# A change to a kernel

A Trainium2 kernel in raw Bass. Each change is traced through the code before it is run; then its result is given, and at the end why.

## The inputs

From the reference program:

~~~python
kernel_name = 'mk_macaron_d1_jaxref_r8_aa1f4d'
~~~

The reference program's inputs, by name, type and shape:

~~~text
L0_attn_x: float32 [4, 512, 256]
L0_attn_W_in: float32 [256, 256]
L0_attn_W_out: float32 [256, 256]
L0_attn_log_A: float32 [32, 8]
L0_attn_W_dt: float32 [32, 256]
L0_attn_b_dt: float32 [32]
L0_ffn_gate_w: float32 [16, 256]
L0_ffn_gate_b: float32 [16]
L0_ffn_w1_shared: float32 [256, 176]
L0_ffn_w2_shared: float32 [176, 256]
L0_ffn_w3_shared: float32 [256, 176]
L0_ffn_w1_routed: float32 [16, 256, 176]
L0_ffn_w2_routed: float32 [16, 176, 256]
L0_ffn_w3_routed: float32 [16, 256, 176]
~~~

## The kernel

This version passes the check below. Parts that the changes do not touch are left out, as marked.

~~~python
import concourse.bass as bass
from concourse import mybir
from contextlib import ExitStack
import numpy as np
B, T, D = 4, 512, 256
H = 176
NE, TOPK = 16, 4
HEADS = 32
P = 128
N = B * T
NT = N // P
DC = D // P
HC = H // 2
HB = H - P
HD = P + 64
NSLOT_MAX = (N * TOPK + NE * (P - 1)) // P
UN = 4
NS = NSLOT_MAX
NT_TE = -(-NS // UN) * UN
STEPS = NT + NS
LAG_X, LAG_H, LAG_E, LAG_T, LAG_Y = 0, 2, 1, 4, 6
PE_UN = 2 * UN
NHD, NHA = 4, 2
PHASE_HIGHS = {9: (4, 0), 11: (4, 1), 13: (5, 0), 14: (5, 1)}
DVE_UP = (0, 1)
POOL_UP = tuple(e for e in range(NE) if e not in DVE_UP)
LAG_HID = 5
NG = NT // 4
# ... lines 29 to 45 stand in the diff
CHAIN_HIGHS = {1: (6, 7, 8, 9), 5: (10,), 8: (11,)}
PICK_HIGHS = {0: 12, 2: 13, 4: 14, 6: 15}
LATE_AFTER = (6, 8, 10, 12)
ROUTED = ((0, NT - 3), (NT - 3, NT))
LAST_SILU = NT - 4
X_GROUPS = ((0, 4), (4, 8), (8, NT))
EPS = 1e-5
ROUND = float(2 ** 23 * P)
W13 = DC * 2 * H
W2C = 2 * D
WE = W13 + W2C
GS = 2 * H + NE
WSH = DC * GS + W2C
MT = 2
CHUNKS = [(t, t + MT) for t in range(0, NT - MT, MT)] + [(t, t + 1) for t in range(NT - MT, NT)]
NMC = len(CHUNKS)
POOL_CHUNKS = 3
NEXT = [(0, NT - MT), (NT - MT, NT)]
M_LAG = 4
MAMBA_E = 12
# ... lines 66 to 73 left out
def build(nc, x_d, w13r_d, w2r_d, w13s_d, w2s_d, wm_d, cst_d, hcst_d, out_d):
# ... lines 75 to 81 left out
    with ctx:
        def sb(name, shape, dt=f32):
            return ctx.enter_context(nc.sbuf_tensor(name, shape, dt))
        def sem(name):
            return ctx.enter_context(nc.semaphore(name))
        xn_dram = nc.dram_tensor("xn_scratch", (N, D), f32, kind="Internal").ap()
        sh_dram = nc.dram_tensor("shared_scratch", (N, D), f32, kind="Internal").ap()
        hid_dram = nc.dram_tensor("shared_hidden", (N, H), f32, kind="Internal").ap()
        ys_dram = nc.dram_tensor("ys_scratch", (NS * P, D), f32, kind="Internal").ap()
        w_base = -(-nc.sbuf_base // 32) * 32
        w_routed = sb("w_routed", [P, NE, 2, WE], f32r)
        w_shared = sb("w_shared", [P, 2, WSH], f32r)
        raw_routed = [nc.alloc_sbuf_tensor_at(f"raw_routed{g}", [P, 2, 2, WE], f32, offset=w_base + g * 4 * WE * 4)
                      for g in range(NE // 2)]
        raw_shared = nc.alloc_sbuf_tensor_at("raw_shared", [P, 2, WSH], f32, offset=w_base + NE * 2 * WE * 4)
        mroom = nc.alloc_sbuf_tensor_at("mamba_room", [P, (NE - MAMBA_E) * 2 * WE], f32, offset=w_base + MAMBA_E * 2 * WE * 4)
        stage = [sb("stage0", [P, WSH]), sb("stage1", [P, WE])]
        xres = sb("xres", [P, NT, D])
        r_base = -(-nc.sbuf_base // 32) * 32
        ring_r = sb("ring_r", [P, 2048], f32r)
        raw_ring = nc.alloc_sbuf_tensor_at("raw_ring", [P, 2048], f32, offset=r_base)
        ring_f = sb("ring_f", [P, 2048])
# ... lines 104 to 110 stand in the diff
        ring_h = ring_f[:, :].bitcast(f16)
        oh = ring_h[:, 2048:3072].rearrange("p (t k e) -> p t k e", t=NT, k=TOPK)
        prod = ring_f[:, 0:1024].rearrange("p (t k e) -> p t k e", t=NT, k=TOPK)
        pickA = [ring_h[:, b * 512:(b + 1) * 512].rearrange("p (k s) -> p k s", k=TOPK) for b in range(3)]
        picks = ([ring_h[:, 1536 + b * TOPK * NS:1536 + (b + 1) * TOPK * NS] for b in range(4)]
                 + [stage[0][:, 336 + b * TOPK * NS // 2:336 + (b + 1) * TOPK * NS // 2].bitcast(f16) for b in range(2)])
        pickA4, pickB4 = ([p.rearrange("p k s -> p (k s)").rearrange("p (s k) -> p s k", k=TOPK) for p in pickA],
                          [picks[b].rearrange("p (s k) -> p s k", k=TOPK) for b in (0, 2, 4)])
        pickB, pickS = ([picks[b].rearrange("p (k s) -> p k s", k=TOPK) for b in (h, h + 2, 4 + h)] for h in range(2))
        cst = sb("cst", [P, NCST])
        hcst = sb("hcst", [P, NHCST], f16)
        ident = cst[:, C_ID:C_ID + P]
        w2_shared = raw_shared[0:HC, 1, DC * GS:WSH]
# ... lines 124 to 127 left out
        lg = sb("lg", [P, NT, NE])
# ... lines 129 to 133 left out
        rstd = sb("rstd", [P, NT])
        nmr = sb("nmr", [P, NT])
        rt = [stage[0], stage[1]]
        si = sb("si", [P, NT * TOPK], i32)
        wk = sb("wk", [P, NT * TOPK])
        tokidx = sb("tokidx", [P, NS], i32)
        nega = sb("nega", [P, DC])
        hid_room = sb("hid_room", [P, 4 * H])
        hid += [hid_room[:, b * 2 * P:(b + 1) * 2 * P] for b in range(2)]
        r0 = lambda a, b: rt[0][:, a:b]
        r1 = lambda a, b: rt[1][:, a:b]
# ... lines 145 to 149 left out
        rawlg = r1(0, 256)
        by_expert = lambda a: a.rearrange("p (e t) -> p e t", e=NE)
        in_order = lambda a: a.rearrange("p (e t) -> p t e", e=NE)
        by_block = lambda a: a.rearrange("p (t e) -> p t e", e=NE)
        segments, rank = r1(0, 256), r1(0, 256)
        step_up, taken = ring_f[:, 0:256], ring_f[:, 0:256]
        whole_pad = ring_f[:, 0:NE * (NT + 1)].rearrange("p (e t) -> p e t", e=NE)
        counted, nth, waiting = ring_f[:, 272:528], ring_f[:, 272:528], ring_f[:, 0:256]
        current = ring_f[:, 528:528 + NE * NT + 1]
        teq = r1(1128, 1128 + NT_TE).bitcast(f16).rearrange("p (h s) -> p h s", h=2)
        m_w = [stage[0][:, 0:512], stage[0][:, 512:1024], stage[1][:, 0:512]]
        m_xT = [mroom[:, b * 512:(b + 1) * 512] for b in range(2)]
        m_xp = mroom[:, 1024:1536]
        m_xn = [mroom[:, 1536 + b * 512:2048 + b * 512].rearrange("p (t d) -> p t d", t=MT) for b in range(2)]
        m_y = [mroom[:, 2560 + b * 512:3072 + b * 512] for b in range(2)]
        early_rows = [r1(0, D), r1(D, 2 * D), r1(864, 864 + D), lg_room[:, 0:D],
                      raw_shared[:, 0, DC * GS:DC * GS + D], raw_shared[:, 0, DC * GS + D:WSH]]
        cg = [mroom[:, 3584 + b * TOPK * D:3584 + (b + 1) * TOPK * D].rearrange("p (k d) -> p k d", k=TOPK) for b in range(ROOMS)]
        shared_rows = [r0(b * D, (b + 1) * D) for b in range(4)]
        early_stats = r1(1120, 1168).rearrange("p (t s) -> p t s", s=6)
        early_mv = r1(1168, 1184).rearrange("p (t s) -> p t s", s=2)
        early_veps, early_tmp = r1(1184, 1192), r1(1192, 1200)
        cgl = [mroom[:, b * TOPK * D:(b + 1) * TOPK * D].rearrange("p (k d) -> p k d", k=TOPK) for b in range(NT - EARLY_TILES)]
        hidb = [r0(b * H, (b + 1) * H) for b in range(HID_AHEAD)]
        hidb += [mroom[:, 8 * TOPK * D + b * H:8 * TOPK * D + (b + 1) * H] for b in range(8)]
        xT4 = [[ring_r[:, (b * 2 + h) * 256:(b * 2 + h + 1) * 256] for h in range(2)] for b in range(4)]
        late = [w_routed[:, g, 0, :].bitcast(f32) for g in range(MAMBA_E, NE)]
        xn = [[late[(t // 4 + 2 * f) % 4][:, t % 4 * D:(t % 4 + 1) * D] for t in range(NT)] for f in range(2)]
        hidk = ([r1(256, 256 + H)] + [r1(512 + b * H, 512 + (b + 1) * H) for b in range(3)]
                + [r0(336 + b * H, 336 + (b + 1) * H) for b in range(4)]
                + [raw_shared[:, 0, DC * GS + b * H:DC * GS + (b + 1) * H] for b in range(2)]
                + [hid_room[:, b * H:(b + 1) * H] for b in range(4)]
                + [ring_f[:, 1536 + b * H:1536 + (b + 1) * H] for b in range(2)])
        m_t = [ring_f[:, b * 512:(b + 1) * 512] for b in range(2)]
        m_r = [ring_f[:, 1024 + b * 512:1024 + (b + 1) * 512] for b in range(2)]
        pb = [ctx.enter_context(nc.psum_tensor(f"bank{i}", [P, 512], f32)) for i in range(8)]
        p_hS, p_yS = [pb[0], pb[3]], [pb[1], pb[2], pb[4], pb[5]]
        p_hE, p_yE = [pb[4], pb[5], pb[7], pb[2]], [pb[6], pb[3]]
        q_xT, q_xp, q_z, q_y = [pb[3], pb[0]], [pb[4], pb[5], pb[2]], [pb[6], pb[1]], pb[7]
# ... lines 189 to 200 left out
        p_pre, p_tot, p_tok, p_te = (pb[0][:, 0:NT * NE], pb[0][:, NT * NE:2 * NT * NE], pb[1][:, 0:NS],
# ... lines 202 to 215 left out
        s_st = sem("shared_hidden_turned")
        s_hs = sem("shared_hidden_copied")
        s_sy = sem("shared_sums")
        s_sa = sem("shared_added")
        s_we = [sem(f"experts_loaded{i}") for i in range(MAMBA_E // 2)]
        s_wf = [sem(f"late_expert_loaded{i}") for i in range(NE - MAMBA_E)]
        s_wm = sem("mamba_loaded")
        s_shi = sem("shared_high")
        s_slo = sem("shared_low")
        s_whi = sem("weights_high")
        s_whd = sem("weights_high_by_dve")
        s_wla = sem("weights_low_up")
        s_wlo = sem("weights_low_down")
        s_ln = sem("variances_ready")
        s_sd = sem("deviation_ready")
# ... lines 231 to 237 stand in the diff
        s_h = sem("hidden_sums")
        s_lg = sem("logits_copied")
        s_a = sem("hidden_first")
        s_m = sem("hidden_product")
        s_s = sem("hidden_silu")
        s_ht = sem("hidden_transposed")
        s_hhi = sem("hT_high")
        s_hlo = sem("hT_low")
        s_y = sem("y_sums")
        s_yo = sem("y_out")
        s_yw = [sem(f"y_written{b}") for b in range(2)]
        s_sig = sem("sigmoid_ready")
        s_mem = sem("members_ready")
        s_cum = sem("counts_ready")
        s_pk = sem("picks_ready")
        s_pkb = sem("pick_tiles_ready")
        s_pka = sem("pick_slots_ready")
        s_pkd = sem("picks_used")
        s_te = sem("tile_ends_ready")
        s_ted = sem("tile_experts_summed")
        s_rt = sem("tile_experts_ready")
        s_ti = sem("token_indices_ready")
        s_cg = [sem(f"late_rows_gathered{b}") for b in range(ROOMS)]
        s_ct = [[sem(f"last_rows_gathered{b}_{q}") for q in range(TOPK)] for b in range(LATE - ROOMS)]
        s_sf = sem("shared_added_first")
        s_cd = sem("combined")
        s_er = [sem(f"early_row_fetched{r}") for r in range(ROWS)]
        s_ea = sem("early_added")
        s_wo = sem("mamba_out_loaded")
        s_dv = sem("dve_chain")
        s_fin = sem("layer_done")
        s_out = sem("out_written")
        m_s = {n: sem("m_" + n) for n in ("var2", "ln2", "r02", "scale2", "var", "ln", "r0", "scale", "xn", "xt", "xin", "xp", "xps", "z",
                                          "abs", "relu", "exp", "log", "sp", "a", "scan", "y", "res", "neg")}
        def tiles_of(k, ring):
            return -(-(NS - k) // ring)
        def highs(f, e):
            return e - NHD + 1 if f == 0 else NE - NHD + e - MAMBA_E + 1
        def combined_before(f, t):
            return TOPK * (f * LATE + max(0, t - EARLY_TILES))
        def combined_to(f, t):
            pair = t // 2
            if tile_by_tile(f, pair):
                return combined_before(f, t + 1)
            return combined_before(f, 2 * pair) + 2 * (TOPK - 1) + t % 2 + 1
        def gathered(f, t, q):
            i = t - EARLY_TILES
            return (s_cg[i], 16 * TOPK * (f + 1)) if i < ROOMS else (s_ct[i - ROOMS][q], 16 * (f + 1))
        def scaled(c):
            return 1 if c < 2 else 2 if c < 4 else c - 1
        def tiles_before(t):
            return min(NS, 4 * (t + 1) + NE - 1)
# ... lines 290 to 296 stand in the diff
            return f * -(-(EARLY - n % ROWS) // ROWS) + n // ROWS + 1
        def turned(n):
            return p_hE[2 + n % 2 if n < 4 else n % 4]
        def steps_in_picks(t):
            first = SH_ENDS + t * (SH_LAST - SH_ENDS) // NT
            return range(first, SH_ENDS + (t + 1) * (SH_LAST - SH_ENDS) // NT)
        def group(f):
            return 16 * 4 * (f + 1)
        def tile_by_tile(f, pair):
            return f == 1 or pair == NT // 2 - 1
        def tiles(c):
            return range(*CHUNKS[c])
        def part(c, q, u=None):
            w = P * len(tiles(c))
# ... lines 311 to 326 left out
        def pipeline(eng, count, stages, un=UN, looped=None):
            last = max(lag for lag, _ in stages)
# ... lines 329 to 339 left out
        def _(sp):
# ... lines 341 to 357 left out
            def xn_out(f, t):
                sp.wait_ge(s_xn, f * NT + t + 1)
                sp.dma_start(xn_dram[t * P:(t + 1) * P, :], xn[f][t]).then_inc(s_xw[t // 4], 16)
            def y_out(f, i, c):
                j = i * UN + c
                sp.wait_ge(s_yo, f * NS + j + 1)
                sp.dma_start(ys_dram[ds(j * P, P), :], yb[c % 2]).then_inc(s_yw[c % 2], 16)
            def hid_out(f, t):
                sp.wait_ge(s_m, f * STEPS + t + 1)
# ... lines 367 to 374 left out
            def hid_in(t):
                if t >= len(hidb):
                    sp.wait_ge(s_st, (t - len(hidb)) // 2 + 1)
# ... lines 378 to 380 left out
            for f in range(2):
# ... lines 382 to 395 left out
                for k in range(UN if f else 0):
# ... lines 397 to 415 left out
                with sp.Fori(1 if f else SHARED_BEHIND[-1] // UN, NS // UN) as i:
                    for k in range(UN):
                        y_out(f, i, k)
                for j in range(NS // UN * UN, NS):
                    y_out(f, 0, j)
                if f == 0:
                    sp.wait_ge(s_ea, EARLY)
# ... lines 423 to 426 left out
            for t in range(NT):
                sp.wait_ge(s_sa, t // 2 + 1)
                if t >= EARLY_TILES:
                    sp.wait_ge(s_cd, combined_to(1, t))
# ... lines 431 to 433 left out
        def _(pool):
            def low(e, rows, cols):
                return pool.tensor_tensor(w_routed[0:rows, e, 1, cols], raw_routed[e // 2][0:rows, e % 2, 1, cols],
                                          w_routed[0:rows, e, 0, cols].bitcast(f32), ALU.subtract)
# ... lines 438 to 443 left out
                if e in POOL_UP:
                    low(e, P, slice(0, W13)).then_inc(s_wlo, 1)
            def norm(f, t):
                for n, (first, _) in enumerate(X_GROUPS):
                    if f == 0 and t == first:
                        pool.wait_ge(s_nm, n + 1)
                if f == 1:
                    pool.wait_ge(m_s["scale2"], 1 if t < NEXT[0][1] else 2)
                    if t == 0:
                        pool.wait_ge(s_cd, combined_to(0, NT - 1))
                    if t == NT // 2:
                        pool.wait_ge(m_s["res"], NMC)
# ... lines 456 to 466 stand in the diff
                    for b in range(2):
# ... lines 468 to 475 stand in the diff
            def combine(f, t):
                for b in range(2):
                    pool.wait_ge(s_yw[b], written(f, b, tiles_before(t)))
                k = t - EARLY_TILES
                if f == 0:
                    if k >= ROOMS:
# ... lines 482 to 493 stand in the diff
                                            ).then_inc(gathered(f, t, q)[0], 16)
            def normalise(c):
                pool.wait_ge(m_s["scale"], scaled(c))
                pool.wait_ge(m_s["xt"], c - 1)
                for q, t in enumerate(tiles(c)):
                    last = pool.tensor_scalar(m_xn[c % 2][:, q, :], xres[:, t, :], rstd[:, t:t + 1], nmr[:, t:t + 1],
                                              ALU.mult, ALU.add)
                last.then_inc(m_s["xn"], 1)
            for f in range(2):
                for t in range(NT):
                    norm(f, t)
                for e in range(0 if f == 0 else MAMBA_E, NE):
                    low_expert(f, e)
                pool.wait_ge(s_ti, f + 1)
                for g in range(NG):
                    pool.wait_ge(s_xw[g], group(f))
                for j in range(NS):
                    gather(f, j)
                    for n in range(EARLY):
                        if early_after(n) == j:
                            fetch_early(f, n)
# ... lines 515 to 521 stand in the diff
                    normalise(c)
        @block.scalar
        def _(act):
            def table(n):
                act.add_instruction(mybir.InstLoadActFuncSet(
                    name=nc.get_next_instruction_name(), act_func_set_id=n, engine=mybir.EngineType.Activation))
            def high_up(f, e):
                if e < MAMBA_E:
                    act.wait_ge(s_we[e // 2], 32)
                else:
                    act.wait_ge(s_wf[e - MAMBA_E], 32 * (f + 1))
                    g = (e - MAMBA_E + 2 * f) % NG
                    act.wait_ge(s_xw[g], group(f))
                    act.wait_ge(s_xt, f * STEPS + 4 * g + 4)
# ... lines 536 to 545 left out
            def act_x(base):
                def stage(i, c):
                    n, b = base + i * UN + c, c % 2
                    act.wait_ge(s_xt, n + 1)
                    act.activation(xT[c % 4][0], p_xT[b][:, 0:DC * P], ACT.Copy).then_inc(s_xhi, 1)
                return stage
            def act_ht(f):
                def stage(i, c):
                    n, b = f * NS + i * UN + c, c % 2
                    act.wait_ge(s_ht, n + 1)
                    if f == 1 or not (isinstance(i, int) and c < 2):
                        act.wait_ge(s_y, n - 1)
                    act.activation(hT[b][0], p_hT[b][:, 0:2 * P], ACT.Copy).then_inc(s_hhi, 1)
                return stage
            def act_first(f, base):
                def stage(i, c):
                    n, b = i * UN + c, c % 2
# ... lines 563 to 565 left out
            def act_slot_out(f):
                def stage(i, c):
                    b = c % 2
                    act.wait_ge(s_y, f * NS + i * UN + c + 1)
                    if not (isinstance(i, int) and i * UN + c < 2):
                        act.wait_ge(s_yw[b], 16 * (f * tiles_of(b, 2) + i * (UN // 2) + c // 2))
                    act.activation(yb[b], p_y[b][:, 0:D], ACT.Copy).then_inc(s_yo, 1)
                return stage
            def early_root(g):
                tt = slice(*SCALED[g])
                act.wait_ge(m_s["var"], g + 1)
                act.activation(rstd[:, tt], early_veps[:, tt], ACT.Ln).then_inc(m_s["ln"], 1)
                act.wait_ge(m_s["ln"], g + 1)
                act.activation(rstd[:, tt], rstd[:, tt], ACT.Exp, scale=-0.5).then_inc(m_s["r0"], 1)
            def act_roots(f):
                def stage(i, c):
                    if f == 0 and isinstance(i, int) and c == TABLE_AFTER:
                        table(SET_LN_EXP)
                        early_root(0)
                return stage
            def act_silu(base):
                def stage(i, c):
                    act.wait_ge(s_m, base + i * UN + c + 1)
                    act.activation(hid[c % 4][:, 0:HD + HB], hid[c % 4][:, 0:HD + HB], ACT.Silu).then_inc(s_s, 1)
                return stage
            def xs_high(f, t):
                act.wait_ge(s_xt, f * STEPS + t + 1)
                if t >= 4:
                    act.wait_ge(s_h, f * STEPS + t - 3)
                act.activation(xT4[t % 4][0], p_xA[t % 4][:, 0:DC * P], ACT.Copy).then_inc(s_xhi, 1)
            def silu(f, t):
                act.wait_ge(s_h, f * STEPS + t + 1)
                act.activation(hidk[t], p_hA[t % 4][:, 0:H], ACT.Silu).then_inc(s_a, 1)
            def logits(f, t):
                act.wait_ge(s_h, f * STEPS + t + 1)
# ... lines 601 to 605 left out
            def copy_early(n):
# ... lines 607 to 609 left out
                act.activation(hTe[n % 3], turned(n)[0:HC, 0:2 * P], ACT.Copy).then_inc(s_eh, 1)
# ... lines 611 to 620 left out
            def copy_hidden(pair):
                act.wait_ge(s_st, pair + 1)
                if pair >= 4:
                    act.wait_ge(s_sy, pair - 3)
# ... lines 625 to 633 left out
            for f in range(2):
                base = f * STEPS
# ... lines 636 to 685 left out
                    for g in range(NG):
                        act.wait_ge(s_hw[g], group(0))
                else:
                    for b in range(4):
                        act.wait_ge(s_sw[b], 16 * (NT // 4))
                pipeline(act, NS, [(LAG_H + 1, act_first(f, base)), (LAG_T + 1, act_ht(f)), (LAG_X, act_x(base)),
                                   (LAG_H + 1, act_silu(base)), (LAG_Y + 1, act_slot_out(f)), (LAG_Y + 1, act_roots(f))],
                         looped=EARLY_FIRST)
                for pair in range(NT // 2 if f else 0):
                    copy_hidden(pair)
                if f == 0:
                    act.activation(nega[:, :], cst[:, C_MB:C_MB + DC], ACT.Exp).then_inc(m_s["neg"], 1)
                    act.wait_ge(m_s["neg"], 1)
                    act.activation(nega[:, :], nega[:, :], ACT.Copy, scale=-1.0).then_inc(m_s["neg"], 1)
                    act.wait_ge(m_s["neg"], 2)
                    def root(c):
                        if c == 1:
                            early_root(1)
                        if c < EARLY_TILES // MT:
                            return
                        tt = slice(*CHUNKS[c])
                        act.wait_ge(m_s["var"], scaled(c))
                        act.activation(rstd[:, tt], veps[:, tt], ACT.Ln).then_inc(m_s["ln"], 1)
                        act.wait_ge(m_s["ln"], scaled(c))
                        act.activation(rstd[:, tt], rstd[:, tt], ACT.Exp, scale=-0.5).then_inc(m_s["r0"], 1)
                    def next_root(g):
                        tt = slice(*NEXT[g])
                        act.wait_ge(m_s["var2"], g + 1)
                        act.activation(rstd[:, tt], veps[:, tt], ACT.Ln).then_inc(m_s["ln2"], 1)
                        act.wait_ge(m_s["ln2"], g + 1)
                        act.activation(rstd[:, tt], rstd[:, tt], ACT.Exp, scale=-0.5).then_inc(m_s["r02"], 1)
                    def normalise(c):
                        if c >= NMC - POOL_CHUNKS:
                            return
                        act.wait_ge(m_s["scale"], scaled(c))
                        if c >= 2:
                            act.wait_ge(m_s["xt"], c - 1)
# ... lines 723 to 726 left out
                    def x_in(c):
                        act.wait_ge(m_s["xt"], c + 1)
                        if c >= 2:
                            act.wait_ge(m_s["xp"], c - 1)
                        act.activation(m_xT[c % 2][:, whole(c)], q_xT[c % 2][:, whole(c)], ACT.Copy).then_inc(m_s["xin"], 1)
                    def xp_in(c):
                        act.wait_ge(m_s["xp"], c + 1)
# ... lines 734 to 736 left out
                    def logarithm(c):
                        b = c % 2
                        act.wait_ge(m_s["z"], c + 1)
                        if c == 1:
                            for k in range(2):
                                act.wait_ge(s_yw[k], 16 * tiles_of(k, 2))
# ... lines 743 to 763 left out
        def _(dve):
# ... lines 765 to 786 left out
            def dve_x(base):
                def stage(i, c):
                    b = c % 4
                    dve.wait_ge(s_xhi, base + i * UN + c + 1)
# ... lines 791 to 793 left out
            def dve_ht(f):
                def stage(i, c):
                    b = c % 2
                    dve.wait_ge(s_hhi, f * NS + i * UN + c + 1)
# ... lines 798 to 801 left out
            def dve_product(base):
                def stage(i, c):
                    b = c % 2
                    dve.wait_ge(s_a, base + i * UN + c + 1)
# ... lines 806 to 808 left out
            def xs_low(f, t):
                dve.wait_ge(s_xhi, f * STEPS + t + 1)
                dve.tensor_tensor(xT4[t % 4][1], p_xA[t % 4][:, 0:DC * P], xT4[t % 4][0].bitcast(f32), ALU.subtract
                                  ).then_inc(s_xlo, 1)
            def product(f, t):
                dve.wait_ge(s_a, f * STEPS + t + 1)
# ... lines 815 to 897 left out
            def pick(f, t):
# ... lines 899 to 901 left out
                if f == 1:
                    lo = lohi[:, q].unsqueeze(1)
                    hi = lohi[:, NT * TOPK + t * TOPK:NT * TOPK + (t + 1) * TOPK].unsqueeze(1)
                    dve.tensor_tensor(pickB4[t % 3], i4[:, 0:NS, :], hi.broadcast_to((P, NS, TOPK)), ALU.is_equal
# ... lines 906 to 909 left out
                dve.tensor_tensor(pickB[t % 3], i4[:, 0:NS, 0].unsqueeze(1).broadcast_to((P, TOPK, NS)),
                                  p_hii[:, q].unsqueeze(2).broadcast_to((P, TOPK, NS)), ALU.is_equal).then_inc(s_pkb, 1)
# ... lines 912 to 923 left out
            def add_early(f):
                def stage(i, c):
                    for n in range(EARLY):
# ... lines 927 to 929 left out
            def row_added(f, n):
                t, r = n // TOPK, n % ROWS
                dve.wait_ge(s_er[r], 16 * rows_fetched(f, n))
                if n % TOPK:
                    dve.wait_ge(s_ea, f * EARLY + n)
# ... lines 935 to 938 left out
            def measured(t):
                dve.wait_ge(s_ea, (t + 1) * TOPK)
                return dve.bn_stats(early_stats[:, t, :], xres[:, t, :])
            def spread(g):
                tt = slice(*SCALED[g])
                for t in range(*SCALED[g]):
                    last = dve.bn_aggr(early_mv[:, t, :], early_stats[:, t, :])
                link(last)
                dve.tensor_scalar(early_veps[:, tt], early_mv[:, tt, 1], EPS, None, ALU.add).then_inc(m_s["var"], 1)
# ... lines 948 to 954 left out
                    dve.tensor_tensor(xres[:, t, :], xres[:, t, :], shared_rows[b], ALU.add).then_inc(s_sf, 1)
                return stage
            def measure_early(f):
                def stage(i, c):
                    for t in range(MEASURED if f == 0 else 0):
                        if c == early_step(t * TOPK + TOPK - 1) + 1:
                            mark(measured(t))
                    if f == 0 and c == early_step(SCALED[0][1] * TOPK - 1) + 3:
                        dve.wait_ge(s_dv, chain[0])
                        spread(0)
                return stage
            def add(f, t, q, wait):
                if wait is not None:
                    dve.wait_ge(s_cd, wait)
                dve.wait_ge(*gathered(f, t, q))
                n = t * TOPK + q
                rows = cgl[t - EARLY_TILES] if f else cg[(t - EARLY_TILES) % ROOMS]
                dve.scalar_tensor_tensor(xres[:, t, :], rows[:, q, :], wk[:, n:n + 1], xres[:, t, :],
                                         ALU.mult, ALU.add).then_inc(s_cd, 1)
            def combine_first(pair, halves):
                if tile_by_tile(0, pair):
                    for b in halves:
                        t = 2 * pair + b
                        for q in range(TOPK):
                            add(0, t, q, combined_before(0, t) + q if q else None)
                    return
                done = combined_before(0, 2 * pair)
                for q in range(TOPK):
                    for b in range(2):
                        add(0, 2 * pair + b, q, done + 2 * q + b - 1 if q else None)
            def shared_sum(pair):
                xp = xres[:, 2 * pair:2 * pair + 2, :].rearrange("p o d -> p (o d)")
                dve.wait_ge(s_sy, pair + 1)
                if 2 * pair >= EARLY_TILES:
                    dve.wait_ge(s_cd, combined_to(1, min(2 * pair + 1, NT - 2)))
                dve.scalar_tensor_tensor(xp, p_yS[pair % 4][:, :], 0.5, xp, ALU.mult, ALU.add).then_inc(s_sa, 1)
            def combine_last(t):
# ... lines 992 to 995 left out
                for pair in SUMS_AFTER.get(t, ()):
                    shared_sum(pair)
            newton = [0]
            def newton_on(n, r, v, w, mean, shift, ready, count, done):
# ... lines 1000 to 1010 left out
                else:
                    dve.scalar_tensor_tensor(shift, mean, -1.0, r, ALU.mult, ALU.mult).then_inc(done, 1)
            def newton_step(n, tt, ready, count, done):
                newton_on(n, rstd[:, tt], veps[:, tt], ntmp[:, tt], mv[:, tt, 0], nmr[:, tt], ready, count, done)
            def early_newton(n, g):
                tt = slice(*SCALED[g])
                newton_on(n, rstd[:, tt], early_veps[:, tt], early_tmp[:, tt], early_mv[:, tt, 0], nmr[:, tt],
                          m_s["r0"], g + 1, m_s["scale"])
# ... lines 1019 to 1028 left out
            for f in range(2):
                base = f * STEPS
# ... lines 1031 to 1068 left out
                pipeline(dve, NS, [(LAG_H + 1, dve_product(base)), (LAG_T + 1, add_early(f)), (LAG_T + 1, dve_ht(f)),
                                   (LAG_X, dve_x(base)), (LAG_X, shared_rows_first(f)), (LAG_X, measure_early(f))],
                         looped=EARLY_FIRST if f else 0)
                if f == 0:
                    for n in range(5):
                        early_newton(n, 0)
                for n in range(EARLY):
                    if early_step(n) >= NS + LAG_T + 1:
                        row_added(f, n)
                dve.wait_ge(s_ea, (f + 1) * EARLY)
                if f == 1:
                    for t in range(EARLY_TILES, NT):
                        combine_last(t)
                else:
                    for t in range(MEASURED, EARLY_TILES):
                        last = measured(t)
                    link(last)
                    spread(1)
                    def combined(c):
                        if c < EARLY_TILES // MT:
                            return
                        combine_first(tiles(c)[0] // 2, [t % 2 for t in tiles(c)])
                        dve.wait_ge(s_cd, combined_to(0, tiles(c)[-1]))
                        for t in tiles(c):
                            last = statistics(t)
                        link(last)
                        for t in tiles(c):
                            last = dve.bn_aggr(mv[:, t, :], stats[:, t, :])
                        link(last)
                        tt = slice(*CHUNKS[c])
                        dve.tensor_scalar(veps[:, tt], mv[:, tt, 1], EPS, None, ALU.add).then_inc(m_s["var"], 1)
                    def own_step(n):
                        def stage_of(c):
                            if c == 1:
                                early_newton(n, 1)
                            if c >= EARLY_TILES // MT:
                                newton_step(n, slice(*CHUNKS[c]), m_s["r0"], scaled(c), m_s["scale"])
                        return stage_of
                    def next_step(n):
                        return lambda g: newton_step(n, slice(*NEXT[g]), m_s["r02"], g + 1, m_s["scale2"])
                    own = [own_step(n) for n in range(5)]
                    following = [next_step(n) for n in range(5)]
                    def softplus(c):
                        dve.wait_ge(m_s["log"], c + 1)
                        dve.tensor_tensor(m_t[c % 2][:, whole(c)], m_t[c % 2][:, whole(c)], m_r[c % 2][:, whole(c)], ALU.add).then_inc(m_s["sp"], 1)
                    def scan(c):
                        dve.wait_ge(m_s["a"], c + 1)
                        if c >= 2:
                            dve.wait_ge(m_s["y"], c - 1)
                        if tiles(c)[0] * P % T:
                            dve.wait_ge(m_s["scan"], c)
# ... lines 1120 to 1151 left out
        @block.tensor
        def _(pe):
            def mm3(out, pairs):
                terms = [(a, b) for (a0, a1, b0, b1) in pairs for a, b in ((a0, b0), (a1, b0), (a0, b1))]
                for q, (a, b) in enumerate(terms):
                    last = pe.matmul(out, a, b, start=(q == 0), stop=(q == len(terms) - 1))
                return last
            e_reg = [[pe.alloc_register(f"expert{g}_{k}") for k in range(UN)] for g in range(2)]
            def pe_experts(i, c):
                if c % UN == 0:
                    pe.reg_load(e_reg[c // UN % 2], te[0:1, ds(i * PE_UN + c, UN)])
            def routed_weights(c):
                e = pe.snap(e_reg[c // UN % 2][c % UN], min_val=0, max_val=NE - 1)
# ... lines 1165 to 1172 stand in the diff
                    last.then_inc(s_xt, 1)
                return stage
            def pe_hidden(base):
                def stage(i, c):
                    n, b = base + i * PE_UN + c, c % 2
                    w = routed_weights(c)
                    if isinstance(i, int):
                        pe.wait_ge(s_xlo, n + 1)
                    pe.wait_ge(s_m, n - 1)
                    hi, lo = xT[c % 4]
                    mm3(p_h[b][:, 0:2 * H], [(hi[:, q * P:(q + 1) * P], lo[:, q * P:(q + 1) * P],
                                              w(P, 0, q * 2 * H, 2 * H), w(P, 1, q * 2 * H, 2 * H)) for q in range(DC)]
                        ).then_inc(s_h, 1)
                return stage
            def pe_out(f):
                def stage(i, c):
                    n, b = f * NS + i * PE_UN + c, c % 2
# ... lines 1190 to 1200 left out
                    last.then_inc(s_y, 1)
                return stage
            def pe_ht(f, base):
                def stage(i, c):
                    n, b = base + i * PE_UN + c, c % 2
                    pe.wait_ge(s_s, f * NS + i * PE_UN + c + 1)
                    if f == 1 and isinstance(i, int) and c < 2:
                        pe.wait_ge(s_hlo, NS + c - 1)
# ... lines 1209 to 1212 left out
            def turn_x(f, t):
# ... lines 1214 to 1216 left out
                if t >= 4:
                    pe.wait_ge(s_xlo, f * STEPS + t - 3)
                for q in range(DC):
                    last = pe.transpose(p_xA[t % 4][:, q * P:(q + 1) * P], xn[f][t][:, q * P:(q + 1) * P], ident)
                last.then_inc(s_xt, 1)
            def hidden(f, t):
                pe.wait_ge(s_xlo, f * STEPS + t + 1)
                if t >= 4:
                    pe.wait_ge(s_m, f * STEPS + t - 3)
# ... lines 1226 to 1230 left out
            def turn_early(n):
# ... lines 1232 to 1237 left out
                for q in range(2):
                    last = pe.transpose(turned(n)[0:HC, q * P:(q + 1) * P], hidk[n][:, q * HC:(q + 1) * HC], ident)
# ... lines 1240 to 1257 left out
            def turn_hidden(pair):
# ... lines 1259 to 1265 left out
                last.then_inc(s_st, 1)
            def shared_out(pair):
# ... lines 1268 to 1274 left out
                last.then_inc(s_sy, 1)
# ... lines 1276 to 1296 left out
            for f in range(2):
                base = f * STEPS
# ... lines 1299 to 1324 left out
                pipeline(pe, NS, [(LAG_X, pe_x(f, base)), (LAG_H, pe_hidden(base)), (LAG_Y, pe_out(f)),
                                  (LAG_E, pe_experts), (LAG_T, pe_ht(f, base))], PE_UN)
# ... lines 1327 to 1332 left out
                if f == 0:
                    pe.wait_ge(s_wm, 16)
                    def turn(c):
# ... lines 1336 to 1342 left out
                        last.then_inc(m_s["xt"], 1)
# ... lines 1344 to 1350 left out
                    def inputs(c):
# ... lines 1352 to 1354 left out
                        by_channel(c, q_xp[c % 3], 0, m_xT[c % 2]).then_inc(m_s["xp"], 1)
# ... lines 1356 to 1386 left out
def kernel(**inputs):
    import concourse.bacc as bacc
# ... lines 1389 to 1396 left out
    w13s = np.concatenate([a["L0_ffn_w1_shared"], a["L0_ffn_w3_shared"], a["L0_ffn_gate_w"].T], axis=1)
    w13s = np.ascontiguousarray(w13s.reshape(DC, P, GS).transpose(1, 0, 2)).reshape(P, DC * GS)
    w2s = np.ascontiguousarray(a["L0_ffn_w2_shared"].reshape(2, HC, D).transpose(1, 0, 2)).reshape(HC, W2C)
    hd = D // HEADS
    wm = [a["L0_attn_W_in"].T, np.repeat(a["L0_attn_W_dt"], hd, axis=0).T, a["L0_attn_W_out"].T]
    wm = np.concatenate([w.reshape(DC, P, D).transpose(1, 0, 2).reshape(P, DC * D) for w in wm], axis=1)
    cst, hcst = _constants()
    cst[:, C_GB:C_GB + NE] = a["L0_ffn_gate_b"][None, :]
    cst[:, C_MB:C_MB + DC] = a["L0_attn_log_A"].reshape(DC, P).T
    cst[:, C_MB + DC:C_MB + 2 * DC] = np.repeat(a["L0_attn_b_dt"], hd).reshape(DC, P).T
    arrays = {
        "x_in": a["L0_attn_x"].reshape(N, D), "w13r": w13r, "w2r": w2r, "w13s": w13s, "w2s": w2s,
# ... lines 1409 to 1415 stand in the diff
    build(nc, *args, out)
    r = run_bass_kernel_spmd(nc, [arrays], core_ids=[0])
    return r.results[0]["out"].reshape(B, T, D)
~~~

## The check

Each version is built for the chip and then run in the instruction-level simulator with its race detector on. The run must end, and the outputs must be finite and agree with the reference within bounds. A version can fail by a data race, a semaphore race, a deadlock, NaN or inf, wrong values, a read of memory that it has not written, or a refusal by the build. The simulator fills memory that was never written with NaN and refuses most reads of bytes that still belong to an earlier tile.

## Change 1, to the kernel above

~~~diff
--- before.py
+++ after.py
@@ -29,17 +29,15 @@
 EARLY_TILES = 8
 EARLY = EARLY_TILES * TOPK
 ROWS = 6
-EARLY_FIRST, EARLY_ADD = 31, 3
+XG = 8
+EARLY_FIRST, EARLY_ADD = 35, 3
 LATE = NT - EARLY_TILES
 ROOMS = 6
 SHARED_FIRST, SHARED_ROUND = 6, 8
 SHARED_BEHIND = (0, 5, 13, 21, 32)
-MEASURED = 5
+MEASURED = 7
 SCALED = ((0, 4), (4, EARLY_TILES))
 TABLE_AFTER = 76
-SHARED_DONE = [("turned", 1)] + [e for p in range(1, NT // 2) for e in (("turned", p + 1), ("out", p))] + [("out", NT // 2)]
-MAMBA_DONE = (("xt", 1), ("xp", 1), ("z", 1), ("xt", 2), ("xp", 2), ("z", 2), ("xt", 3), ("y", 1), ("xp", 3), ("z", 3),
-              ("xt", 4), ("y", 2), ("xp", 4), ("z", 4), ("xt", 5))
 SH_BEFORE, SH_ENDS, SH_LAST = 1, 12, NT
 HID_AHEAD = 6
 SUMS_AFTER = {9: (0, 1), 10: (2,), 11: (3,), 12: (4,), 13: (5,), 14: (6, 7)}
@@ -104,7 +102,8 @@
         ring_x = sb("ring_x", [P, 1024], f32r)
         xT = [[ring[:, (b * 2 + h) * 256:(b * 2 + h + 1) * 256] for h in range(2)] for ring in (ring_r, ring_x) for b in range(2)]
         hT = [[ring_r[:, 1024 + (b * 2 + h) * 256:1024 + (b * 2 + h + 1) * 256] for h in range(2)] for b in range(2)]
-        xg = [ring_f[:, k * D:(k + 1) * D] for k in range(UN)]
+        ring_g = sb("ring_g", [P, (XG - UN) * D])
+        xg = [ring_f[:, k * D:(k + 1) * D] for k in range(UN)] + [ring_g[:, k * D:(k + 1) * D] for k in range(XG - UN)]
         hid = [ring_f[:, 1024 + b * 2 * P:1024 + (b + 1) * 2 * P] for b in range(2)]
         up = [stage[1][:, 512 + b * H:512 + (b + 1) * H] for b in range(2)]
         yb = [ring_f[:, 1536 + b * D:1536 + (b + 1) * D] for b in range(2)]
@@ -231,7 +230,7 @@
         s_nm = sem("norm_scales_ready")
         s_xn = sem("xn_ready")
         s_xw = [sem(f"xn_written{k}") for k in range(NG)]
-        s_g = [sem(f"gathered{k}") for k in range(UN)]
+        s_g = [sem(f"gathered{k}") for k in range(XG)]
         s_xt = sem("x_transposed")
         s_xhi = sem("xT_high")
         s_xlo = sem("xT_low")
@@ -290,7 +289,7 @@
         def written(f, b, n):
             return 16 * (f * tiles_of(b, 2) + (n - b + 1) // 2)
         def early_after(n):
-            return max(4 * (n // TOPK) + EARLY_FIRST, EARLY_FIRST + 2 * n)
+            return max(4 * (n // TOPK) + EARLY_FIRST, EARLY_FIRST + 7 * n // 5)
         def early_step(n):
             return early_after(n) + EARLY_ADD
         def rows_fetched(f, n):
@@ -456,11 +455,11 @@
                 pool.tensor_scalar(xn[f][t], xres[:, t, :], rstd[:, t:t + 1], nmr[:, t:t + 1], ALU.mult, ALU.add
                                    ).then_inc(s_xn, 1)
             def gather(f, j):
-                if j >= UN:
-                    pool.wait_ge(s_xt, f * STEPS + NT + j - UN + 1)
-                pool.indirect_dma_start(xg[j % UN], None, xn_dram,
+                if j >= XG:
+                    pool.wait_ge(s_xt, f * STEPS + NT + j - XG + 1)
+                pool.indirect_dma_start(xg[j % XG], None, xn_dram,
                                         bass.IndirectOffsetOnAxis(ap=tokidx[:, j:j + 1], axis=0)
-                                        ).then_inc(s_g[j % UN], 16)
+                                        ).then_inc(s_g[j % XG], 16)
             def fetch_early(f, n):
                 t, q = divmod(n, TOPK)
                 if q == 0:
@@ -468,8 +467,6 @@
                         pool.wait_ge(s_yw[b], written(f, b, tiles_before(t)))
                 if n >= ROWS:
                     pool.wait_ge(s_ea, f * EARLY + n - ROWS + 1)
-                if early_after(n) >= NS:
-                    pool.wait_ge(s_y, f * NS + NS - EARLY + n - 1)
                 pool.indirect_dma_start(early_rows[n % ROWS], None, ys_dram[0:tiles_before(t) * P, :],
                                         bass.IndirectOffsetOnAxis(ap=si[:, n:n + 1], axis=0)
                                         ).then_inc(s_er[n % ROWS], 16)
@@ -482,12 +479,6 @@
                         pool.wait_ge(s_cd, combined_to(f, t - ROOMS))
                 for q in range(TOPK):
                     n = t * TOPK + q
-                    if f == 0 and q % 2 == 0 and 2 * k + q // 2 >= 1:
-                        reached, chunks = MAMBA_DONE[2 * k + q // 2 - 1]
-                        pool.wait_ge(m_s[reached], chunks)
-                    if f == 1 and q % 2 == 0 and 2 * k + q // 2 >= 1:
-                        done, pairs = SHARED_DONE[2 * k + q // 2 - 1]
-                        pool.wait_ge(s_st if done == "turned" else s_sy, pairs)
                     room = cgl[t - EARLY_TILES] if f else cg[(t - EARLY_TILES) % ROOMS]
                     pool.indirect_dma_start(room[:, q, :], None, ys_dram[0:tiles_before(t) * P, :],
                                             bass.IndirectOffsetOnAxis(ap=si[:, n:n + 1], axis=0)
@@ -515,7 +506,6 @@
                 for n in range(EARLY):
                     if early_after(n) >= NS:
                         fetch_early(f, n)
-                pool.wait_ge(s_y, (f + 1) * NS)
                 for t in range(EARLY_TILES, NT):
                     combine(f, t)
                 for c in range(NMC - POOL_CHUNKS if f == 0 else NMC, NMC):
@@ -1165,8 +1155,8 @@
                 return lambda rows, h, a, m: w_routed[0:rows, ds(e, 1), h, a:a + m]
             def pe_x(f, base):
                 def stage(i, c):
-                    b, k = c % 2, c % UN
-                    pe.wait_ge(s_g[k], 16 * (f * tiles_of(k, UN) + i * (PE_UN // UN) + c // UN + 1))
+                    b, k = c % 2, c % XG
+                    pe.wait_ge(s_g[k], 16 * (f * tiles_of(k, XG) + i * (PE_UN // XG) + c // XG + 1))
                     pe.wait_ge(s_xlo, base + i * PE_UN + c - 1)
                     for q in range(DC):
                         last = pe.transpose(p_xT[b][:, q * P:(q + 1) * P], xg[k][:, q * P:(q + 1) * P], ident)
@@ -1409,7 +1399,7 @@
         "wm": wm, "cst": cst, "hcst": hcst,
     }
     arrays = {"in_" + k: np.ascontiguousarray(v) for k, v in arrays.items()}
-    nc = bacc.Bacc("TRN2", target_bir_lowering=False, num_devices=1, dynamic_dma_scratch_size=8192)
+    nc = bacc.Bacc("TRN2", target_bir_lowering=False, num_devices=1, dynamic_dma_scratch_size=4096)
     args = [nc.dram_tensor(k, v.shape, mybir.dt.from_np(v.dtype), kind="ExternalInput").ap()
             for k, v in arrays.items()]
     out = nc.dram_tensor("out", (N, D), mybir.dt.float32, kind="ExternalOutput").ap()
~~~

### Trace

1. Hunks in order.
 - Constants: `XG = 8` is new, `EARLY_FIRST` goes 31 to 35, `MEASURED` 5 to 7, and `SHARED_DONE` and `MAMBA_DONE` go.
 - `ring_g` [128, 1024] fp32 is new, and `xg` has 8 slots (4 in `ring_f`, 4 in `ring_g`).
 - `s_g` has 8 semaphores.
 - `early_after` has slope 7/5 in place of 2.
 - `gather` uses modulus XG.
 - `fetch_early` loses its `s_y` wait.
 - `combine` loses the `MAMBA_DONE` and `SHARED_DONE` waits.
 - The Pool main line loses `pool.wait_ge(s_y, (f + 1) * NS)` before `combine`.
 - `pe_x` uses XG.
 - The DMA scratch goes from 8192 to 4096.

2. Constants: N = 2048, NT = 16, NS = (8192 + 2032)//128 = 79, STEPS = 95, PE_UN = 8, EARLY = 32, LATE = 8. `SHARED_DONE` and `MAMBA_DONE` were read in `combine`, and those readers go with them; no other printed line names them.

3. Space: `ring_g` costs 4·256·4 = 4096 bytes per partition, and the scratch shrinks by 4096. The net growth is zero if the scratch is taken from the same budget. The Trainium skill's SBUF page describes that scratch as a descriptor carveout out of the partition. Is 4096 too small for one gather? A gather moves 128 rows, and nothing printed sets a limit that this exceeds. The debugging page does warn that too many Pool descriptors can hang, so a small risk stays open.

4. Gather ring. For j = 8, slot 0, the wait is `s_xt >= f*95 + 16 + 1`, the transpose of tile 0, which is the last reader of slot 0. For j = 40 it is tile 32, and for j = 78 (slot 6) tile 70. Each one names the previous user of the slot. For f = 1, j < 8 there is no such wait. Pool has by then passed `s_ti >= 2`, and its f = 1 `norm` waited for `m_s["res"]`, which follows the mixer that PE runs after its f = 0 pipeline. The slots are free.

5. `pe_x` counts. `tiles_of(k, 8)` is 10 for k = 0..6 and 9 for k = 7, which sums to 79. The wait is `16*(f*tiles_of + i*1 + c//8 + 1)`. With i = 0, c = 0 it is 16; with tile 8 it is 32, whether written as i = 1, c = 0 or as c = 8; tile 78 (slot 6) gives 160; f = 1, tile 0 gives 176. Each is reached only by its own gather, since the next gather of a slot waits for the transpose. Closed.

6. Early schedule. `early_after(n)` = 35 + 7n//5, which dominates 35 + 4(n//4). n = 0 gives 35, n = 15 gives 56, n = 27 gives 72, n = 31 gives 78. None reaches 79, so the Pool tail loop fetches nothing, and the removed `s_y` wait in `fetch_early` was conditional on a case that no longer occurs. `early_step(31)` = 81 is below NS + 5 = 84, so no row is left to the DVE tail; the stage's own test lies in lines left out.

7. Could the early fetch deadlock? Fetch n waits for `s_ea` of row n−6, added at DVE step `early_after(n-6)+3`. The difference `early_after(n) - early_after(n-6)` is at least 8, so the gathers that step needs are already issued. The wait on `s_yw` for t = 7 needs 47 tiles written, while gathers have reached 70 or more. The first fetch follows gather 35, which waited on the transpose of tile 27, the same tile as gather 31 with four slots. No cycle.

8. `MEASURED = 7`: t = 6 is measured at c = `early_step(27)+1` = 76, at most 78, so it occurs; t = 7 would be 82 and stays in the tail. `spread(0)` falls at c = `early_step(15)+3` = 62, after t = 3 at 60. `TABLE_AFTER = 76` comes after it on ACT. `EARLY_FIRST` as the looped bound keeps its residue modulo 4. Closes as far as the printed lines go.

9. Now the removed `pool.wait_ge(s_y, (f + 1) * NS)`. What did it protect? `combine` for f = 0 writes `cg[b]` = `mroom[3584 + 1024b : 4608 + 1024b]`. `mroom` is placed at `w_base + MAMBA_E * 2 * WE * 4`, the bytes of `w_routed` experts 12 to 15. WE = 704 + 512 = 1216, so each expert takes 2432 words: expert 13 is 2432 to 4864, expert 14 is 4864 to 7296, expert 15 is 7296 to 9728. `cg[0]` (3584 to 4608) covers the last 64 high words and most of the low half of expert 13, and `cg[5]` ends at 9728, in the low half of expert 15. So these rooms are routed weights while PE still runs routed tiles.

10. What orders the first such write now? `combine(0, 8)` keeps only `pool.wait_ge(s_yw[b], written(f, b, tiles_before(t)))`. `tiles_before(8)` = min(79, 36 + 15) = 51. Since k = 0, the `s_cd` wait does not apply. Before that, Pool's strongest wait on PE is gather 78's `s_xt`, tile 70 transposed. The last fetches' waits cover 47 written tiles and 26 added rows. Nothing covers `pe_hidden` of tiles 71 to 78 or `pe_out` of the last tiles.

11. PE's reads: `routed_weights(c)` returns `w_routed[0:rows, ds(e, 1), h, a:a + m]`, with e loaded from `te`, min 0 and max 15. When tile 70 has been transposed, `pe_hidden` (lag 2) and `pe_out` (lag 6) still owe the following tiles, and tile 78's transpose must await its own gather. The Pool DMA into `cg[0]` sits right behind that gather on the queue. Later rooms do not help: t = 9 to 13 wait for 55, 59, 63, 67 and 71 written tiles, all short of 79.

12. Might the late tiles never use experts 13 to 15? The bound 4(t + 1) + NE − 1 shows tiles ordered by token block with up to one open tile per expert, so high experts are not confined to early slots, and partial tiles of the experts belong late. The exact order of `te` is computed in omitted lines. An expert of 13 to 15 among roughly the last 28 tiles, unwaited at the first write, is nearly certain, since 16 experts share 79 tiles.

13. For f = 1, `cgl` runs from `mroom[0]` to 8192, experts 12 to 15 again, with the same missing wait. The `SHARED_DONE` waits, also gone, implied that PE had moved on. In f = 0 the `MAMBA_DONE` waits began only after the first pair of gathers, so the deleted `s_y` wait was the one guard for `cg[0]`.

14. Forecast: the ring of eight and the new schedule hold. The late gathers can overwrite weights that PE matmuls have yet to read, with no semaphore between them. The race detector should report this as a data race in f = 0, ahead of any wrong value. What remains for a pass is only an expert order that avoids 13 to 15 in the late tiles of f = 0 and 12 to 15 in those of f = 1.

Verdict before the run: it fails with a data race (chance of passing: 9 in 100).

### Result

The version failed with a data race.

~~~text
RaceCondition: Single-core race (core 0)
WRITE(mamba_room_58) without proper synchronization with prior op READ(w_routed) which is PE instruction #1315, but this WRITE is only synchronized with PE instructions through #1304. The current op is SDMA packets on SWDGE queue 0 (qPoolDynamic) engines 0,1,2,3,4,5,6,7,8,9,10,11,12,13,14,15 (#116 on engine 0).
Prior Instruction I-7845 :  PE Matmult out=[dt.float32@bank3_set:[[512, 128], [1, 352]]] in=[dt.float32r@w_routed_set:R[PE_tmp_7842][[38912, 128], [1, 352]], dt.float32r@ring_x_set+768:[[1024, 128], [1, 128]]] start_tensor_calc=False stop_tensor_calc=False tile_size=(128, 128) tile_position=(0, 0) 
Current Instruction I-1057 :  PL DMACopy out=[dt.float32@mamba_room_58_set+4864:[[9728, 128], [1, 256]]] in=[dt.float32@ys_scratch_set:[[256, 7040], [1, 256]], dt.int32@si_set+37:[[64, 128], [1, 1]], R[Pool_last_index_1055]] queue=qPoolDynamic mode=Copy oob_is_err=True cce_op=AluOpType.bypass single_packet=False ant_dge_precooked=False  update:S[late_rows_gathered1]+=16
~~~

## Trying a fix

Steps 9 to 11 found this fault. Offset 4864 in `mamba_room` is `cg[1]`, q = 1, and `si` + 37 is t = 9. It starts expert 14, read by PE #1315, while Pool's waits reach only #1304. The deleted `s_y` wait must return, for both passes.

~~~diff
--- before.py
+++ after.py
@@ -507,4 +507,5 @@
                     if early_after(n) >= NS:
                         fetch_early(f, n)
+                pool.wait_ge(s_y, (f + 1) * NS)
                 for t in range(EARLY_TILES, NT):
                     combine(f, t)
~~~

The wait for `(f + 1) * NS` puts every routed matmul of the pass before the first write to `cg` or `cgl`. All 79 gathers and 32 early fetches are issued by then, so PE can reach the count without Pool. The ring of eight, the earlier fetches and the dropped per-pair waits stay. The remaining risk is the halved DMA scratch with gathers no longer paced, or a second-pass fault that rests on left-out lines. Chance of passing: 83 in 100.

The patched version passed the check.

The pass confirms that the restored wait closes the race, and that the eight-slot ring, early schedule and 4096 scratch hold together in the check; the patched version was not run on a chip. It cures the fault and gives up overlap of late gathers with the last routed tiles. The second-pass wait was not tested alone. The message prints the matmul's expert only as a register, so "read by PE #1315" for expert 14 is inferred from the bytes of the write, which all lie in expert 14. "The earlier fetches" holds for rows 7 to 31 only: against the kernel before the change, rows 0 to 5 are fetched one or more gathers later and row 6 at the same one.

## Why change 1 failed

A DMA into bytes that alias weights needs a wait that covers the last matmul reading them. Before the change, `s_y` at `(f + 1) * NS` gave that for every row; it covers the earlier hidden matmuls too, since PE matmuls complete in program order (the Trainium skill, TensorE page). A chip's results could be harmed: gathered rows may replace weights PE has still to read, depending on timing (not run).

The trace in hindsight. The forecast was right. Steps 9 and 10 decided it, with the aliasing and the missing order. Step 11, "sits right behind that gather on the queue", is false: `early_after(31)` = 78, so `fetch_early(0, 31)` is issued between. Step 13, "the one guard for `cg[0]`", does not hold for rows 2 and 3: they also waited for `MAMBA_DONE[0]`, `("xt", 1)`, which PE signals after its pipeline. The reported write was guarded by the removed `pool.wait_ge(s_y, (f + 1) * NS)` and by a removed `MAMBA_DONE` wait as well. Step 10's "strongest wait" leaves out what `s_ea >= 26` implies through the DVE; those stage lines are left out. Step 12 guessed the expert order; the message reports `cg[1]`, not `cg[0]`. Its "roughly the last 28 tiles, unwaited" is also too many: 79 − 51 counts only the `s_yw` wait, while step 10's wait for tile 70's transpose already covers, by PE program order, the matmuls that PE issued before it. Step 3's scratch doubt is settled for the check: the patched version keeps 4096 and passed.

To carry over. When a change removes waits ahead of DMAs into a buffer that aliases weights, map the buffer's words to the weights and check that a remaining wait covers the last matmul that reads them; a wait for some tiles written need not.
